# A change to a kernel

A Trainium2 kernel in raw Bass for eight cores. Each change is traced through the code before it is run; then its result is given, and at the end why.

## The inputs

From the reference program:

~~~python
kernel_name = 'mk_adj_resnorm_d2_adj_r2_e01957'
_drawn_inputs = setup_inputs
def setup_inputs(seed: int=0):
    np.random.seed(seed)
    _w = jnp.asarray
    def _rec_inputs():
        import jax
        import jax.numpy as jnp
        _gk = jax.random.key(seed)
        x = -0.0002928 + 1 * jax.random.normal(jax.random.fold_in(_gk, 1), (2048, 512), jnp.float32)
        _a = jax.random.bernoulli(jax.random.fold_in(_gk, 2), 0.000976562, (2048, 2048))
        _a = jnp.logical_or(_a, jnp.swapaxes(_a, -1, -2))
        _a = jnp.logical_or(_a, jnp.eye(2048, dtype=bool))
        _af = _a.astype(jnp.float32)
        adj = _af
        return (x, adj)
    x, adj = _rec_inputs()
    def _L0_gnn_setup():
        import jax, jax.numpy as jnp
        import numpy as np
        N = 2048
        D_IN = 512
        H = 16
        DH = D_IN // H
        ALPHA = 0.2
        MASK_VAL = -65500.0
        key = jax.random.key(seed)
        ks = jax.random.split(key, 7)
        x = jax.random.normal(ks[0], (N, D_IN), dtype=jnp.float32)
        adj = jax.random.randint(ks[1], (N, N), 0, 2).astype(jnp.float32)
        s = 1.0 / np.sqrt(D_IN)
        W_seq = jax.random.normal(ks[2], (D_IN, D_IN), dtype=jnp.float32) * s
        a1 = jax.random.normal(ks[3], (DH,), dtype=jnp.float32) / np.sqrt(DH)
        a2 = jax.random.normal(ks[4], (DH,), dtype=jnp.float32) / np.sqrt(DH)
        W_out = jax.random.normal(ks[5], (D_IN, D_IN), dtype=jnp.float32) * s
        b_out = jax.random.normal(ks[6], (D_IN,), dtype=jnp.float32) * 0.01
        return {'x': x, 'adj': adj, 'W_seq': W_seq, 'a1': a1, 'a2': a2, 'W_out': W_out, 'b_out': b_out}
    _L0_gnn_all = _L0_gnn_setup()
    _L0_gnn_in = {k: v for k, v in _L0_gnn_all.items() if k in ('W_seq', 'a1', 'a2', 'W_out', 'b_out')}
    del _L0_gnn_all
    def _L1_gnn_setup():
        import jax, jax.numpy as jnp
        import numpy as np
        N = 4096
        IN_FEATURES = 512
        OUT_FEATURES = 512
        key = jax.random.key(seed)
        k_x, k_adj, k_w, k_b = jax.random.split(key, 4)
        x = jax.random.normal(k_x, (N, IN_FEATURES), dtype=jnp.float32)
        adj = jax.random.uniform(k_adj, (N, N), dtype=jnp.float32)
        stdv = 1.0 / np.sqrt(OUT_FEATURES)
        weight = jax.random.uniform(k_w, (IN_FEATURES, OUT_FEATURES), dtype=jnp.float32, minval=-stdv, maxval=stdv)
        bias = jax.random.uniform(k_b, (OUT_FEATURES,), dtype=jnp.float32, minval=-stdv, maxval=stdv)
        return {'x': x, 'adj': adj, 'weight': weight, 'bias': bias}
    _L1_gnn_all = _L1_gnn_setup()
    _L1_gnn_in = {k: v for k, v in _L1_gnn_all.items() if k in ('weight', 'bias')}
    del _L1_gnn_all
    return {'x': x, 'adj': adj, 'L0_gnn_W_seq': _L0_gnn_in['W_seq'], 'L0_gnn_a1': _L0_gnn_in['a1'], 'L0_gnn_a2': _L0_gnn_in['a2'], 'L0_gnn_W_out': _L0_gnn_in['W_out'], 'L0_gnn_b_out': _L0_gnn_in['b_out'], 'L1_gnn_weight': _L1_gnn_in['weight'], 'L1_gnn_bias': _L1_gnn_in['bias']}
def setup_inputs(seed=0):
    import zlib
    import numpy as np
    out = dict(_drawn_inputs(seed))
    spreads = {}
    factors = {'L0_gnn_b_out': 3.896, 'L1_gnn_bias': 3.878}
    for name, (base, spread) in spreads.items():
        noise = np.random.default_rng([zlib.crc32(name.encode()), seed]).standard_normal(out[name].shape)
        drawn = base * np.exp(spread * noise) if base else spread * noise
        out[name] = jnp.asarray(drawn.astype(out[name].dtype))
    for name, factor in factors.items():
        out[name] = (out[name] * factor).astype(out[name].dtype)
    return out
~~~

## The kernel

This version passes the check below. Parts that the changes do not touch are left out, as marked.

~~~python
import numpy as np
import concourse.bass as bass
from concourse import mybir
from contextlib import ExitStack
P = 128
N = 2048
D = 512
H = 16
DH = D // H
T = N // P
KC = D // P
CORES = 8
OWN = N // CORES
OT = OWN // P
# ... lines 15 to 17 left out
RT = NR // P
# ... lines 19 to 25 left out
BATCHES = [(2, 4), (4, 6), (6, 8)]
# ... lines 27 to 33 left out
FIRST_MIXED = 3
# ... lines 35 to 40 left out
TABLE = D + 2 * H
BLOCK = 4
STAGED = 8
AUX = D + OWN
GROUPS = [(0, 4), (4, 8), (8, 12), (12, 14), (14, 15), (15, 16)]
PROJECTIONS = 4
HALVED = (0, 1, 2)
ROWS = 5
LONG_ROW = RT % ROWS
CB = BLOCK * P
NB = N // CB
# ... lines 52 to 60 left out
STEEP = 2.0 ** 40
# ... lines 62 to 69 left out
fp32, fp16 = mybir.dt.float32, mybir.dt.float16
fp8, u8, u32, i32 = mybir.dt.float8e4, mybir.dt.uint8, mybir.dt.uint32, mybir.dt.int32
# ... lines 72 to 78 left out
        self.nc, self.ctx, self.stage, self.sems, self.again = nc, ctx, stage, io["sems"], io["again"]
    def sb(self, name, shape, dt):
        return self.ctx.enter_context(self.nc.sbuf_tensor(name, shape, dt))
    def pb(self, name, shape, dt):
        return self.ctx.enter_context(self.nc.psum_tensor(name, shape, dt))
    def sem(self, name):
        if (self.stage, name) not in self.sems:
            taken = self.again.pop() if self.again else self.nc.alloc_semaphore(f"{self.stage}_{name}")
            self.sems[self.stage, name] = taken
        return self.sems[self.stage, name]
# ... lines 89 to 97 left out
        self.bias = r.sb("bias", [P, 2, D], fp32)
        self.x1 = r.sb("x1_own", [P, OT, D], fp32)
        self.g16 = [r.sb(f"edge_sums_{w}", [P, KC, OWN], fp16) for w in ("h", "l")]
class Lists:
    def __init__(self, nc, ctx, io):
# ... lines 103 to 107 left out
        self.first = r.sb("first", [P, SETS], fp32)
        self.end = r.sb("end", [P, SETS], fp32)
# ... lines 110 to 114 left out
        self.before = r.sb("before", [P, P], fp16)
# ... lines 116 to 120 left out
        self.verdict = r.sb("verdict", [P, 3 + SETS], fp32)
        self.ones_row = r.sb("ones_row", [1, P], fp32)
        self.ones16 = r.sb("ones16", [P, P], fp16)
        self.long_row = r.sb("long_row", [P, RT, P], fp16)
        self.row_scores = r.sb("row_scores", [P, SETS, 2, H], fp32)
# ... lines 126 to 131 stand in the diff
        features, held = KC * 2 * CB, BUFFERS * W * TABLE
        room = r.sb("room", [P, max(held, features + ROWS * ROW + N)], fp32)
        self.nodes = room[:, 0:held].rearrange("p (u k c) -> p u k c", u=BUFFERS, k=W)
        self.features = room[:, 0:features]
        self.from_own = room[:, held:held + RT * OWN // 2].bitcast(fp16).rearrange("p (t n) -> p t n", t=RT)
        xs = self.features.rearrange("p (u k n) -> p u k n", k=KC, u=2)
        self.xs = [xs[:, 0], xs[:, 1], xs[:, 0], self.xr[:, OT:OT + KC]]
        edges = room[:, features:features + ROWS * ROW].rearrange("p (u n) -> p u n", n=ROW)
# ... lines 140 to 144 left out
        self.pad_rows = edges[:, ROWS - 1, 0:TABLE]
        self.node = room[:, features + ROWS * ROW:features + ROWS * ROW + N]
def prepare(nc, kept, lists, io):
    with ExitStack() as ctx:
        r = Room(nc, ctx, "prepare", io)
        sb, pb, sem = r.sb, r.pb, r.sem
# ... lines 151 to 153 left out
        wf = sb("wf", [P, KC, D], fp32)
# ... lines 155 to 163 left out
        w2f = (own16.rearrange("p t n -> p (t n)").bitcast(fp32).rearrange("p (k n) -> p k n", k=KC), wf[:])
# ... lines 165 to 171 stand in the diff
            return late_staged[:, first - STAGED:end - STAGED] if first < T - 1 else last_staged
        ranks = lists.places[:, 0:P]
# ... lines 174 to 181 left out
        before = lists.before
        one_each = sb("one_each", [P, OTHER], fp32)
        flag = sb("flag", [P, OTHER], fp32)
        flag16 = sb("flag16", [P, OTHER + 1], fp16)
# ... lines 186 to 192 stand in the diff
        pad_row = sb("pad_row", [P, RT], fp32)
# ... lines 194 to 210 left out
        long_far = sb("long_far", [P, RT], fp32)
        long_rank = sb("long_rank", [P, RT], fp32)
        long_picks = sb("long_picks", [P, RT, P], fp16)
        long_data = sb("long_data", [P, RT, 2], fp16)
        psq = [pb(f"psq{u}", [P, D], fp32) for u in range(PROJECTIONS)]
# ... lines 216 to 222 stand in the diff
        counts = small[:, 0:OTHER + 1]
        listed_at = small[:, 16:16 + 2 * (RT - OT)].rearrange("p (q c) -> p q c", c=2)
        seen = small[:, 32:32 + OTHER]
        long_counts = small[:, 64:64 + RT + 1]
# ... lines 227 to 229 left out
        x_loaded = [sem(f"x_loaded{b}") for b in range(NB)]
# ... lines 231 to 237 stand in the diff
        w_high = sem("w_high")
        w_split = sem("w_split")
        multiplied = sem("multiplied")
        wa_step = sem("wa_step")
# ... lines 242 to 244 left out
        w2_split = sem("w2_split")
        x_high = sem("x_high")
        x_split = sem("x_split")
        projected = sem("projected")
# ... lines 249 to 255 stand in the diff
        rank_step = sem("rank_step")
# ... lines 257 to 260 left out
        idx_ready = sem("idx_ready")
        degreed = sem("degreed")
        searched = sem("searched")
        long_step = sem("long_step")
        long_counted = sem("long_counted")
        long_picked = sem("long_picked")
# ... lines 267 to 278 left out
        def splits(blocks):
            return blocks + len([b for b in HALVED if b < blocks])
        block = ctx.enter_context(nc.Block())
        @block.sync
        def _(sp):
            def load_x(b):
                if b == 2:
                    sp.wait_ge(x_split, splits(1))
# ... lines 287 to 290 left out
            sp.dma_start(wf[:], split_rows("w_seq")).then_inc(w_loaded, 16)
# ... lines 292 to 296 left out
            load_x(3)
# ... lines 298 to 319 stand in the diff
            for m in (before, ids, kept.idf, kept.idb, lists.ones16, lists.ones_row, one_each):
# ... lines 321 to 326 left out
            for at, value in ((lists.pad_rows[:, 0:H], 0.0), (lists.pad_rows[:, H:2 * H], NONE),
# ... lines 328 to 350 left out
            for at, count in ((most[:, 0:OT], CHUNKS[0]), (most[:, OT:RT - 1], W), (most[:, RT - 1:RT], CHUNKS[RT - 1])):
                nc.gpsimd.memset(at, float(count * P)).then_inc(consts_ready, 1)
# ... lines 353 to 367 left out
            def fetch_edges(t):
                if t >= ROWS:
                    pool.wait_ge(degreed, t - ROWS + 1)
                    pool.wait_ge(searched, t - ROWS + 1)
                if t == ROWS - 1:
                    pool.wait_ge(pad_in, 16)
                nc.gpsimd.indirect_dma_start(rows[t % ROWS], None, io["adj"],
                                             bass.IndirectOffsetOnAxis(ap=idx[:, t:t + 1], axis=0)
                                             ).then_inc(edges_in[t % ROWS], 16)
# ... lines 377 to 389 stand in the diff
            nc.gpsimd.indirect_dma_start(rows[LONG_ROW], None, io["adj"],
                                         bass.IndirectOffsetOnAxis(ap=idx[:, LONG:LONG + 1], axis=0)
                                         ).then_inc(lists.long_edges_in, 16)
        @block.scalar
        def _(act):
            def x_cut(b):
                act.wait_ge(x_loaded[b], 16)
                if b >= 2:
                    act.wait_ge(projected, BLOCK * (b - 1))
                    act.wait_ge(scored, BLOCK * (b - 1))
                for c in np.split(np.arange(CB), 2 if b in HALVED else 1):
                    at = slice(c[0], c[-1] + 1)
                    nc.scalar.activation(xp[0][:, :, b % 2, at], xs[b][:, :, at], ACT.Copy).then_inc(x_high, 1)
            def stage(t):
                act.wait_ge(projected, t + 1)
# ... lines 405 to 411 stand in the diff
                act.wait_ge(scored, t + 1)
                nc.scalar.activation(sc[:, t].rearrange("p s h -> p (s h)"), psc[t % 2][:], ACT.Copy, scale=1.0 / UP)
                nc.scalar.activation(staged(t, t + 1)[:, 0, 0:2 * H], psc[t % 2][:], ACT.Copy, scale=1.0 / UP
                                     ).then_inc(tile_scored, 1)
            def count(t):
                if t < OT:
                    act.wait_ge(own_edges_in[t], 16)
                else:
                    act.wait_ge(edges_in[t % ROWS], 16 * ((t - OT) // ROWS + 1))
                    act.wait_ge(wa_step, KC)
# ... lines 422 to 425 left out
            def w2_cut(m):
                act.wait_ge(w2_loaded[m], 16)
                nc.scalar.activation(kept.w16[m][0][:], w2f[m], ACT.Copy, scale=UP).then_inc(w2_high[m], 1)
# ... lines 429 to 431 left out
            for k in range(0, KC, 2):
                nc.scalar.activation(wp16[0][:, k:k + 2, 0:D], wf[:, k:k + 2], ACT.Copy, scale=UP).then_inc(w_high, 1)
# ... lines 434 to 465 left out
        def _(dve):
# ... lines 467 to 513 left out
            def spread_rows(t):
                at = lists.spreads[:, BASE[t] * P:(BASE[t] + CHUNKS[t]) * P]
                dve.wait_ge(offset_step, 4)
                dve.wait_ge(listing, 1)
                dve.wait_ge(w2_split, 1)
                nc.vector.tensor_scalar(at, lists.places[:, 0:CHUNKS[t] * P], lists.end[:, t:t + 1], None,
                                        ALU.is_lt).then_inc(spread_step, 1)
                dve.wait_ge(spread_step, t + 1)
                nc.vector.scalar_tensor_tensor(at, lists.places[:, 0:CHUNKS[t] * P], lists.first[:, t:t + 1], at,
                                               ALU.is_ge, ALU.mult).then_inc(spread_made, 1)
# ... lines 524 to 559 left out
            for t in range(OTHER):
                nc.vector.tensor_scalar(picks[:, t, :], ranks, in_row[:, t:t + 1], None,
                                        ALU.is_equal).then_inc(picked, 1)
# ... lines 563 to 566 left out
            nc.vector.scalar_tensor_tensor(pad_row[:, OT:RT], listed_at[:, :, 1], 0.0, lists.elsewhere[:, OT:RT, 0],
                                           ALU.is_equal, ALU.mult).then_inc(idx_step, 1)
            nc.vector.scalar_tensor_tensor(pad[:, OT:RT], listed_at[:, :, 1], 0.0, empty_row[:, OT:RT],
                                           ALU.is_equal, ALU.mult).then_inc(idx_step, 1)
            dve.wait_ge(idx_step, 1)
            nc.vector.tensor_tensor(idx[:, OT:RT], listed_at[:, :, 0], pad_row[:, OT:RT], ALU.add).then_inc(idx_ready, 1)
# ... lines 573 to 577 left out
            nc.vector.tensor_tensor(idx_aux[:, OT:RT], listed_at[:, :, 0], pad[:, OT:RT], ALU.add).then_inc(idx_ready, 1)
# ... lines 579 to 581 left out
            dve.wait_ge(wa_step, KC)
# ... lines 583 to 590 left out
            search(4)
            search(5)
# ... lines 593 to 600 stand in the diff
                                    ALU.add).then_inc(long_step, 1)
            dve.wait_ge(degreed, RT)
            nc.vector.scalar_tensor_tensor(is_long[:], degree[:], float(K), listed[:], ALU.is_gt,
                                           ALU.mult).then_inc(long_step, 1)
            dve.wait_ge(long_step, 2)
            nc.vector.tensor_copy(long16[:, 0:RT], is_long[:]).then_inc(long_step, 1)
# ... lines 607 to 612 stand in the diff
                                           ALU.is_equal, ALU.mult).then_inc(list_step, 1)
            dve.wait_ge(list_step, 1)
            nc.vector.tensor_tensor(chosen[:], spread(lists.one_to_eight[:][:, None, :], [P, 2 * CHUNKS[0], K]),
                                    spread(behind[:][:, :, None], [P, 2 * CHUNKS[0], K]), ALU.is_equal).then_inc(list_step, 1)
            dve.wait_ge(list_step, 3)
            nc.vector.tensor_tensor(chosen[:], chosen[:], own_list[:, :, 0:K], ALU.mult).then_inc(list_step, 1)
            dve.wait_ge(list_step, 4)
            nc.vector.tensor_reduce(column[:], chosen[:], AX.X, ALU.add).then_inc(list_step, 1)
# ... lines 621 to 634 stand in the diff
            nc.vector.scalar_tensor_tensor(long_pad[:], lists.long_last[:], float(N), lists.elsewhere[:, 0, 0:1],
                                           ALU.is_equal, ALU.mult).then_inc(unused, 1)
# ... lines 637 to 640 left out
            nc.vector.tensor_scalar(lists.idx_s1[:, LONG:LONG + 1], long_pad[:], float(TABLE // H), None, ALU.mult)
# ... lines 642 to 644 left out
        def _(pe):
            def x_tile(x, k, t):
                return xp[x][:, k, t // BLOCK % 2, t % BLOCK * P:(t % BLOCK + 1) * P]
            def project(t):
                b = t // BLOCK
                pe.wait_ge(x_split, splits(b) + 1 if b in HALVED and t % BLOCK < BLOCK // 2 else splits(b + 1))
                if t >= PROJECTIONS:
                    pe.wait_ge(tile_staged, t - PROJECTIONS + 1)
# ... lines 653 to 665 left out
            def count_long():
                pe.wait_ge(long_step, 5)
                nc.tensor.matmul(long_counts, before[:], long16[:], start=True, stop=False)
                nc.tensor.matmul(long_counts, lists.ones16[:], long_sofar[:], start=False, stop=True).then_inc(long_counted, 1)
# ... lines 670 to 682 left out
            def list_long():
                pe.wait_ge(long_picked, RT)
                for t in range(RT):
# ... lines 686 to 691 stand in the diff
            pe.wait_ge(w_split, KC // 2)
# ... lines 693 to 696 left out
            for j in range(OTHER):
                for t in range(OT):
                    last = nc.tensor.matmul(seen[:, j:j + 1], own16[:, t, OWN + j * P:OWN + (j + 1) * P],
# ... lines 700 to 713 left out
            for t in range(BLOCK + 1, AHEAD + 1):
                project(t)
            pe.wait_ge(wa_split, 1)
            for t in range(BLOCK):
                score(t)
            project(AHEAD + 1)
            for t in range(BLOCK, 2 * BLOCK):
                score(t)
# ... lines 722 to 733 stand in the diff
        r = Room(nc, ctx, "lists", io)
        sb, pb, sem = r.sb, r.pb, r.sem
        nodes, idx = lists.nodes, lists.idx
        wh, wl = kept.w16[0]
        found2 = sb("found2", [P, K], u32)
# ... lines 739 to 793 left out
        al_high = sem("al_high")
        long_masked = sem("long_masked")
        long_searched = sem("long_searched")
        long_found = sem("long_found")
        long_step = sem("long_step2")
# ... lines 799 to 850 left out
        x_split = sem("x_split")
# ... lines 852 to 857 stand in the diff
        own_z = sem("own_z")
# ... lines 859 to 863 left out
        written = sem("written")
# ... lines 865 to 877 left out
        def mixed_in(n):
            if n == FIRST_MIXED:
                return [t for t in range(RT) if ORDER.index(t) < n]
            return [t for t in range(RT) if ORDER.index(t) == n - 1 >= FIRST_MIXED]
# ... lines 882 to 884 left out
            return kept.x1[:, t, :] if t < OT else x1r[:, t % 2, :]
# ... lines 886 to 895 stand in the diff
                for k in range(edges_of(n)):
                    nc.gpsimd.indirect_dma_start(
                        nodes[:, n % BUFFERS, k, :], None, io["table"],
                        bass.IndirectOffsetOnAxis(ap=lists.edges[:, BASE[ORDER[n]] + k:BASE[ORDER[n]] + k + 1], axis=0)
                    ).then_inc(nodes_in[n % BUFFERS], 16)
            def fetch_scores(s):
                nc.gpsimd.indirect_dma_start(
                    lists.row_scores[:, s, 0, :], None, io["table"].rearrange("n (r h) -> (n r) h", h=H),
# ... lines 904 to 916 left out
            def weigh_last(n):
                pool.wait_ge(e_exp, n + 1)
                for k in range(by_dve(n), edges_of(n)):
                    v = nodes[:, n % BUFFERS, k, 2 * H:TABLE].rearrange("p (h d) -> p h d", h=H)
                    nc.gpsimd.tensor_tensor(v, v, spread(el[:, n % 2, k, :][:, :, None], [P, H, DH]),
                                            ALU.mult).then_inc(last_weighed, 1)
# ... lines 923 to 928 stand in the diff
                if n < SETS:
                    if n >= BUFFERS:
                        pool.wait_ge(set_summed, n - BUFFERS + 1)
# ... lines 932 to 937 stand in the diff
                    fetch(n)
                if n - 2 in HELPED:
                    weigh_last(n - 2)
                if n == SETS + 2:
                    pool.wait_ge(x_split, OT)
                    for t in range(OT):
                        nc.gpsimd.tensor_tensor(kept.x1[:, t], kept.x1[:, t], kept.bias[:, 1, :], ALU.add).then_inc(own_biased, 1)
# ... lines 945 to 950 left out
        def _(act):
# ... lines 952 to 956 left out
            def keep_rows(s):
                j, c = TURNS.index(s), CHUNKS[s]
                act.wait_ge(rows_turned, j + 1)
                nc.scalar.activation(edge_rows[:, BASE[s]:BASE[s] + c, :], turning[j % 2][:, 0:c, :], ACT.Copy).then_inc(rows_ready, 1)
            def x1_high(t):
# ... lines 962 to 965 left out
                nc.scalar.activation(xp[:, u, 0], z[:, u], ACT.Identity, bias=shift[:, u], scale=rs[:, u]).then_inc(x1_ready, 1)
                if t < RT - 1:
                    nc.scalar.activation(x1(t), z[:, u], ACT.Identity, bias=shift[:, u], scale=rs[:, u]).then_inc(x1_ready, 1)
            def high(t):
# ... lines 970 to 973 left out
                nc.scalar.activation(hp[:, u, 0], ht[:, u], ACT.Copy).then_inc(h_high, 1)
# ... lines 975 to 982 left out
            def turned(t):
# ... lines 984 to 986 left out
                nc.scalar.activation(h_t[:, t % 2].rearrange("p w k n -> p (w k n)"),
                                     ph[:].rearrange("p w k n -> p (w k n)"), ACT.Copy).then_inc(h_out, 1)
            keep_rows(0)
            keep_rows(1)
            keep_rows(2)
# ... lines 992 to 1002 stand in the diff
                early, late = ([], mixed_in(n)) if LATE_WEIGHTS < n < HELPED[0] else (mixed_in(n), [])
# ... lines 1004 to 1022 left out
            for u in range(2):
# ... lines 1024 to 1027 left out
                nc.scalar.activation(kept.g16[0][:, 2 * u:2 * u + 2], pg[u][:], ACT.Copy).then_inc(sums_high, 1)
        @block.vector
        def _(dve):
            def guards(first, end):
                base = 4 if first else 0
                if first:
                    dve.wait_ge(s1_in, 16 * (end - first))
# ... lines 1035 to 1046 left out
            def spread_rows(s):
                j = TURNS.index(s) - OT
                at = lists.spreads[:, BASE[s] * P:(BASE[s] + CHUNKS[s]) * P]
                nc.vector.tensor_scalar(at, lists.places[:, 0:CHUNKS[s] * P], lists.end[:, s:s + 1], None,
                                        ALU.is_lt).then_inc(spread_step, 1)
                dve.wait_ge(spread_step, j + 1)
                nc.vector.scalar_tensor_tensor(at, lists.places[:, 0:CHUNKS[s] * P], lists.first[:, s:s + 1], at,
                                               ALU.is_ge, ALU.mult).then_inc(spread_made, 1)
# ... lines 1055 to 1072 left out
            def list_batch(i):
                first, end = BATCHES[i]
# ... lines 1075 to 1116 left out
            def h_low(t):
                dve.wait_ge(h_high, t + 1)
# ... lines 1119 to 1124 stand in the diff
                u = t % 2
                dve.wait_ge(y_exp, t + 1)
                nc.vector.scalar_tensor_tensor(ye[:, u], y[:, u], 0.0, ye[:, u], ALU.max, ALU.add).then_inc(y_elu, 1)
            def add_x(t):
                u = t % 2
                dve.wait_ge(y_elu, t + 1)
                if t < OT:
                    dve.wait_ge(lists.aux_own_in, 16)
                else:
                    dve.wait_ge(lists.aux_listed_in, 16 * (RT - OT))
# ... lines 1135 to 1149 left out
            def x_low(t):
                dve.wait_ge(x1_ready, 2 * t + 2)
                nc.vector.tensor_tensor(xp[:, t % 2, 1], x1(t), xp[:, t % 2, 0], ALU.subtract).then_inc(x_split, 1)
            def find_long():
                dve.wait_ge(lists.long_edges_in, 16)
                nc.vector.scalar_tensor_tensor(lists.rest, lists.node, lists.long_last[:], lists.rows[LONG_ROW],
                                               ALU.is_gt, ALU.mult).then_inc(long_masked, 1)
# ... lines 1157 to 1288 left out
        def _(pe):
# ... lines 1290 to 1488 left out
        self.al = r.sb("al", [P, RT, OWN], fp16)
        self.sums = r.sb("edge_sums", [P, KC, OWN], fp32)
def clear(nc, sems):
    with nc.Block() as block:
        @block.sync
        def _(sp):
            for s in sems:
                sp.sem_clear(s)
def dense_values(nc, kept, ways, io):
    with ExitStack() as ctx:
        r = Room(nc, ctx, "dense_values", io)
        sb, pb, sem = r.sb, r.pb, r.sem
# ... lines 1501 to 1503 left out
        wf = sb("dwf", [P, KC, D], fp32)
# ... lines 1505 to 1509 left out
        psq = [pb(f"dpsq{u}", [P, D], fp32) for u in range(2)]
# ... lines 1511 to 1519 left out
        x_split = sem("x_split")
# ... lines 1521 to 1526 left out
        block = ctx.enter_context(nc.Block())
        @block.sync
        def _(sp):
            sp.dma_start(wf[:], io["w_seq"].rearrange("(k p) n -> p k n", p=P)).then_inc(w_loaded, 16)
            for k in range(KC):
                sp.dma_start(xs[:, k, :], io["x_t"][k * P:(k + 1) * P, :]).then_inc(x_loaded[k], 16)
            sp.wait_ge(scores_out, NB)
            sp.dma_start(io["s1_rows"], s1r[:]).then_inc(scores_in, 16)
            sp.wait_ge(scores_in, 16)
        @block.scalar
        def _(act):
            act.wait_ge(exp_in, 1)
            nc.scalar.activation(F[:, 0], tt[:], ACT.Exp).then_inc(exp_out, 1)
            nc.scalar.activation(F[:, 1], tt[:], ACT.Exp, scale=SLOPE).then_inc(exp_out, 1)
            act.wait_ge(w_loaded, 16)
            nc.scalar.activation(wp16[0][:], wf[:], ACT.Copy, scale=UP).then_inc(w_high, 1)
            for k in range(KC):
                act.wait_ge(x_loaded[k], 16)
                nc.scalar.activation(xp[0][:, k], xs[:, k], ACT.Copy).then_inc(x_high, 1)
            for t in range(T):
                act.wait_ge(scaled, 2 * t + 2)
                nc.scalar.activation(V[:, t, :, 0:CV], vt[:, t % 2].rearrange("p h a c -> p h (a c)"),
                                     ACT.Copy).then_inc(v_high, 1)
        @block.vector
        def _(dve):
# ... lines 1552 to 1582 left out
        def _(pe):
            for b in range(NB):
                for t in range(BLOCK):
                    last = nc.tensor.transpose(pst[b][:, t * P:(t + 1) * P], sc[:, BLOCK * b + t, 0, :], kept.idf[:])
                last.then_inc(scores_turned, 1)
            pe.wait_ge(w_split, 1)
            pe.wait_ge(x_split, KC)
            for t in range(T):
                if t >= 2:
                    pe.wait_ge(scaled, 2 * t - 2)
                for k in range(KC):
                    for m, (x, w) in enumerate(PARTS):
                        last = nc.tensor.matmul(psq[t % 2][:], xp[x][:, k, t * P:(t + 1) * P], wp16[w][:, k, :],
                                                start=(k == 0 and m == 0), stop=(k == KC - 1 and m == 2))
                last.then_inc(projected, 1)
def dense_rows(nc, kept, ways, io, half):
    with ExitStack() as ctx:
        r = Room(nc, ctx, "dense_rows", io)
        sb, pb, sem = r.sb, r.pb, r.sem
# ... lines 1602 to 1617 left out
        block = ctx.enter_context(nc.Block())
        @block.sync
        def _(sp):
            for a in range(2):
                sp.dma_start(ways.s1b[a][:], io["s1_rows"][a:a + 1, half * NR:(half + 1) * NR].to_broadcast([P, NR])
                             ).then_inc(heads_in, 16)
            sp.dma_start(alf[:], io["own_cols"][half * NR:(half + 1) * NR, :].rearrange("(t p) i -> p t i", p=P)
                         ).then_inc(al_in, 16)
            for t in range(RT):
                if t >= 2:
                    sp.wait_ge(edges_cast, t - 1)
                n = (half * RT + t) * P
                sp.dma_start(at[:, t % 2], io["adj"][n:n + P, :]).then_inc(edges_in[t % 2], 16)
            sp.wait_ge(heads_in, 32)
        @block.gpsimd
        def _(pool):
            pool.wait_ge(al_in, 16)
            nc.gpsimd.tensor_copy(ways.al[:], alf[:])
            for t in range(RT):
                pool.wait_ge(edges_in[t % 2], 16 * (t // 2) + 16)
                if t >= 2:
                    pool.wait_ge(edges_turned, 2 * (t - 1))
                nc.gpsimd.tensor_copy(ab[:, t % 2], at[:, t % 2]).then_inc(edges_cast, 1)
        @block.scalar
        def _(act):
            act.wait_ge(row_step, 4)
            nc.scalar.activation(ea[:], ea[:], ACT.Exp).then_inc(row_exp, 1)
            for t in range(RT):
                for f in range(2):
                    act.wait_ge(edges_turned, 2 * t + f + 1)
                    nc.scalar.activation(adjT[:, t, f * (T // 2):(f + 1) * (T // 2), :], pat[f][:], ACT.Copy,
                                         scale=float(FP8_ONE)).then_inc(edges_out, 1)
        @block.vector
        def _(dve):
            nc.vector.tensor_tensor(t1[:], kept.sc[:, half * RT:(half + 1) * RT, 0, :],
                                    spread(kept.G[:, None, H:2 * H], [P, RT, H]), ALU.add).then_inc(row_step, 1)
            dve.wait_ge(row_step, 1)
            nc.vector.scalar_tensor_tensor(lr[:], t1[:], SLOPE, t1[:], ALU.mult, ALU.max).then_inc(row_step, 1)
            dve.wait_ge(row_step, 2)
            nc.vector.tensor_tensor(ea[:, :, 0], t1[:], lr[:], ALU.subtract).then_inc(row_step, 1)
            nc.vector.scalar_tensor_tensor(ea[:, :, 1], t1[:], SLOPE, lr[:], ALU.mult, ALU.subtract).then_inc(row_step, 1)
            dve.wait_ge(row_exp, 1)
            nc.vector.tensor_copy(AB[:, :, 0], ea[:, :, 0])
            nc.vector.tensor_scalar(AB[:, :, 1], ea[:, :, 1], -1.0, None, ALU.mult)
        @block.tensor
        def _(pe):
            for t in range(RT):
                pe.wait_ge(edges_cast, t + 1)
                for f in range(2):
                    if t:
                        pe.wait_ge(edges_out, 2 * (t - 1) + f + 1)
                    for b in range(T // 2):
                        c = (f * (T // 2) + b) * P
                        last = nc.tensor.transpose(pat[f][:, b, :], ab[:, t % 2, c:c + P], kept.idb[:])
                    last.then_inc(edges_turned, 1)
def dense_way(nc, kept, io):
    sems, halves = io["sems"], ("dense_rows", "dense_attend", "dense_finish")
# ... lines 1675 to 1686 left out
def dense_attend(nc, ways, io, half):
    with ExitStack() as ctx:
        r = Room(nc, ctx, "dense_attend", io)
        sb, pb, sem = r.sb, r.pb, r.sem
# ... lines 1691 to 1723 left out
        block = ctx.enter_context(nc.Block())
        @block.sync
        def _(sp):
            for h in range(2, H):
                sp.wait_ge(masked, NCH * (h - 1))
                sp.dma_start(s1b[h % 2][:], io["s1_rows"][h:h + 1, half * NR:(half + 1) * NR].to_broadcast([P, NR])
                             ).then_inc(head_in[h % 2], 16)
        @block.scalar
        def _(act):
# ... lines 1733 to 1741 left out
            for h in range(H):
# ... lines 1743 to 1746 left out
                for c in range(NCH):
                    for j in range(CH * c + CH // 2, CH * (c + 1)):
                        ins = nc.scalar.activation(edge[a][:, j, :].bitcast(fp8), s1b[a][:], ACT.Sigmoid,
                                                   bias=S2[:, h, 1, j:j + 1], scale=STEEP, saturate=False)
# ... lines 1751 to 1755 left out
        def _(dve):
# ... lines 1757 to 1794 left out
        def _(pe):
# ... lines 1796 to 1821 left out
        def _(pool):
            def join_plain(it):
                pool.wait_ge(plain_out, 3 * it + 3)
                nc.gpsimd.tensor_tensor(plain[:], asum[:, :, 0:C], asum[:, :, C:CV], ALU.add).then_inc(plain_joined, 1)
                pool.wait_ge(plain_joined, it + 1)
                nc.gpsimd.tensor_tensor(plain[:], plain[:], spread(AB[:, it, 1, :][:, :, None], [P, H, C]),
                                        ALU.mult).then_inc(plain_step, 1)
                pool.wait_ge(plain_step, 2 * it + 1)
                nc.gpsimd.tensor_tensor(hid[:, it], hid[:, it], plain[:], ALU.subtract).then_inc(plain_step, 1)
                pool.wait_ge(plain_step, 2 * it + 2)
            nc.gpsimd.memset(hid[:], 0.0).then_inc(joined, 1)
            pool.wait_ge(joined, 1)
            for it in range(RT):
                if it:
                    join(pool, nc.gpsimd, 2 * it - 1)
                    join_plain(it - 1)
                join(pool, nc.gpsimd, 2 * it)
            join_plain(RT - 1)
def dense_finish(nc, kept, ways, io, half):
    with ExitStack() as ctx:
        r = Room(nc, ctx, "dense_finish", io)
        sb, pb, sem = r.sb, r.pb, r.sem
        hid, al, idb = ways.hid, ways.al, kept.idb
# ... lines 1845 to 1871 left out
        first = OT if half == 0 else 0
        def x1(t):
            return kept.x1[:, t, :] if t < first else x1r[:, t % 2, :]
        block = ctx.enter_context(nc.Block())
        @block.sync
        def _(sp):
            for t in range(RT):
                sp.dma_start(xr[:, t, :], io["x_rows"][(half * RT + t) * P:(half * RT + t + 1) * P, :]).then_inc(x_in[t], 16)
        @block.gpsimd
        def _(pool):
# ... lines 1882 to 1904 left out
        def _(act):
# ... lines 1906 to 1942 left out
        def _(dve):
# ... lines 1944 to 1989 left out
        def _(pe):
# ... lines 1991 to 2020 left out
def write_own(nc, kept, io):
    with ExitStack() as ctx:
        r = Room(nc, ctx, "write", io)
        sb, pb, sem = r.sb, r.pb, r.sem
# ... lines 2025 to 2034 left out
        consts_set, xb_ready, mixed, z_ready, stats_ready, var_ready, eps_added, rstd_ready, o_ready, \
            written = (sem(n + "_own") for n in (
                "consts_set", "xb_ready", "mixed", "z_ready", "stats_ready", "var_ready",
                "eps_added", "rstd_ready", "o_ready", "written"))
        block = ctx.enter_context(nc.Block())
        @block.sync
        def _(sp):
            for t in range(OT):
                sp.wait_ge(o_ready, t + 1)
                sp.dma_start(io["out"][t * P:(t + 1) * P, :], y[:, t]).then_inc(written, 16)
            sp.wait_ge(written, 16 * OT)
        @block.gpsimd
        def _(pool):
            nc.gpsimd.memset(consts[:, 0:1], EPS).then_inc(consts_set, 1)
            nc.gpsimd.memset(consts[:, 1:2], -0.5).then_inc(consts_set, 1)
            for t in range(OT):
                nc.gpsimd.tensor_tensor(xb[:, t], kept.x1[:, t], kept.bias[:, 1, :], ALU.add).then_inc(xb_ready, 1)
            pool.wait_ge(consts_set, 2)
            for t in range(OT):
                pool.wait_ge(var_ready, t + 1)
                nc.gpsimd.tensor_tensor(ve[:, t], mv[:, t, 1:2], consts[:, 0:1], ALU.add).then_inc(eps_added, 1)
                pool.wait_ge(eps_added, t + 1)
                nc.gpsimd.tensor_tensor(rs[:, t], ve[:, t], consts[:, 1:2], ALU.pow).then_inc(rstd_ready, 1)
        @block.vector
        def _(dve):
            for t in range(OT):
                dve.wait_ge(mixed, t + 1)
                dve.wait_ge(xb_ready, t + 1)
                nc.vector.scalar_tensor_tensor(z[:, t], po[t][:], 1.0 / UP, xb[:, t], ALU.mult, ALU.add).then_inc(z_ready, 1)
                dve.wait_ge(z_ready, t + 1)
                nc.vector.bn_stats(st[:, t], z[:, t]).then_inc(stats_ready, 1)
                dve.wait_ge(stats_ready, t + 1)
                nc.vector.bn_aggr(mv[:, t], st[:, t]).then_inc(var_ready, 1)
            for t in range(OT):
                dve.wait_ge(rstd_ready, t + 1)
                nc.vector.tensor_scalar(y[:, t], z[:, t], mv[:, t, 0:1], rs[:, t], ALU.subtract,
                                        ALU.mult).then_inc(o_ready, 1)
        @block.tensor
        def _(pe):
            for t in range(OT):
                for k in range(KC):
                    for m, (x, w) in enumerate(PARTS):
# ... lines 2077 to 2082 stand in the diff
    nc = bass.Bass("TRN2", target_bir_lowering=False)
    io = {name: nc.dram_tensor(name, shape, fp32, kind="ExternalInput").ap() for name, shape in INPUTS.items()}
    io["out"] = nc.dram_tensor("out", [OWN, D], fp32, kind="ExternalOutput").ap()
    io["table"] = nc.dram_tensor("table", [N + P, TABLE], fp32, kind="Internal").ap()
    io["s1_rows"] = nc.dram_tensor("s1_rows", [H, N], fp32, kind="Internal").ap()
    io["sems"], io["again"] = {}, []
    with ExitStack() as ctx:
        kept = Kept(nc, ctx, io)
        with ExitStack() as short:
            lists = Lists(nc, short, io)
            prepare(nc, kept, lists, io)
# ... lines 2094 to 2104 stand in the diff
    x, adj = np.asarray(x), np.asarray(adj)
    biases = np.concatenate([np.asarray(L0_gnn_b_out), np.asarray(L1_gnn_bias)])
    shared = {"w_seq": L0_gnn_W_seq, "a12": np.concatenate([np.asarray(L0_gnn_a1), np.asarray(L0_gnn_a2)]),
              "w_out": L0_gnn_W_out, "w_gcn": L1_gnn_weight, "biases": np.tile(biases, (P, 1))}
    shared = {name: np.ascontiguousarray(np.asarray(a)) for name, a in shared.items()}
    in_maps = []
    for c in range(CORES):
# ... lines 2112 to 2114 left out
        aux = np.concatenate([np.concatenate([x_c, own_cols], axis=1), np.zeros((P, AUX), x.dtype)])
# ... lines 2116 to 2119 left out
~~~

## The check

Each version is built for the chip and then run in the instruction-level simulator with its race detector on. The run must end, and the outputs must be finite and agree with the reference within bounds. A version can fail by a data race, a semaphore race, a deadlock, NaN or inf, wrong values, a read of memory that it has not written, or a refusal by the build. The simulator fills memory that was never written with NaN and refuses most reads of bytes that still belong to an earlier tile.

## Change 1, to the kernel above

~~~diff
--- before.py
+++ after.py
@@ -126,6 +126,8 @@
         self.aux = r.sb("aux_rows", [P, RT, AUX], fp32)
         self.xr = self.aux[:, :, 0:D]
         self.al = self.aux[:, :, D:AUX]
+        self.idx_aux = r.sb("idx_aux", [P, RT], u32)
+        self.table_in = r.sem("table_in")
         self.aux_own_in = r.sem("aux_own_in")
         self.aux_listed_in = r.sem("aux_listed_in")
         self.long_edges_in = r.sem("long_edges_in")
@@ -165,7 +167,7 @@
         picks = lists.spreads[:, 0:OTHER * P].rearrange("p (t r) -> p t r", r=P)
         early_staged = sb("staged", [P, STAGED, TABLE], fp32)
         late_staged = lists.features[:, 0:(T - 1 - STAGED) * TABLE].rearrange("p (u c) -> p u c", c=TABLE)
-        last_staged = wf[:].rearrange("p k n -> p (k n)")[:, 0:TABLE].rearrange("p (u c) -> p u c", u=1)
+        last_staged = lists.pad_rows.rearrange("p (u c) -> p u c", u=1)
         def staged(first, end):
             if first < STAGED:
                 return early_staged[:, first:end]
@@ -186,7 +188,7 @@
         sofar = sb("sofar", [P, OTHER + 1], fp16)
         far = sb("far", [P, OTHER], fp32)
         rank = sb("rank", [P, OTHER], fp32)
-        idx_aux = sb("idx_aux", [P, RT], u32)
+        idx_aux = lists.idx_aux
         empty_row = lists.empty_row
         warm = sb("warm", [P, 2], fp32)
         pad = sb("pad", [P, RT], fp32)
@@ -216,7 +218,7 @@
         psc = [pb(f"psc{u}", [P, 2 * H], fp32) for u in range(2)]
         small = pb("small", [P, BANK], fp32)
         turns = pb("turns", [P, BANK], fp32)
-        plong = turns[:].bitcast(fp16).rearrange("p (t n) -> p t n", t=RT)
+        plong = psq[0][:].bitcast(fp16).rearrange("p (t n) -> p t n", t=RT)
         own_list = turns[:, 0:2 * CHUNKS[0] * COLUMNS].rearrange("p (c n) -> p c n", n=COLUMNS)
         own_sums = turns[:, BANK // 2:BANK // 2 + 2 * OT].rearrange("p (a t) -> p a t", a=2)
         other_sums = psc[0][:, 0:2 * (RT - OT)].rearrange("p (a t) -> p a t", a=2)
@@ -231,7 +233,6 @@
         own_edges_in = [sem(f"own_edges_in{t}") for t in range(OT)]
         edges_in = [sem(f"edges_in{u}") for u in range(ROWS)]
         w2_loaded = [sem(f"w2_loaded{m}") for m in range(2)]
-        bias_loaded = sem("bias_loaded")
         filled = sem("filled")
         warmed = sem("warmed")
         consts_ready = sem("consts_ready")
@@ -249,7 +250,6 @@
         tile_staged = sem("tile_staged")
         scored = sem("scored")
         tile_scored = sem("tile_scored")
-        table_in = sem("table_in")
         seen_counted = sem("seen_counted")
         flag_step = sem("flag_step")
         counted = sem("counted")
@@ -298,22 +298,17 @@
             sp.wait_ge(pad_filled, 3)
             sp.dma_start(io["table"][N:N + P, :], lists.pad_rows).then_inc(pad_in, 16)
             load_x(2)
-            sp.dma_start(kept.bias[:].rearrange("p m n -> p (m n)"), io["biases"]).then_inc(bias_loaded, 16)
             sp.wait_ge(seen_counted, 1)
             sp.dma_start(w2f[0], split_rows("w_out")).then_inc(w2_loaded[0], 16)
             sp.wait_ge(w_split, KC // 2)
             sp.wait_ge(multiplied, 2 * KC)
             sp.dma_start(w2f[1], split_rows("w_gcn")).then_inc(w2_loaded[1], 16)
-            sp.wait_ge(wa_step, KC)
-            sp.dma_start(lists.aux[:, 0:OT, :], io["aux"][0:OWN, :].rearrange("(t p) n -> p t n", p=P)
-                         ).then_inc(lists.aux_own_in, 16)
             table = io["table"].rearrange("(t p) c -> p t c", p=P)
             for first, end in GROUPS:
                 sp.wait_ge(tile_staged, end)
                 sp.wait_ge(tile_scored, end)
-                sp.dma_start(table[:, first:end, :], staged(first, end)).then_inc(table_in, 16)
-            sp.wait_ge(table_in, 16 * len(GROUPS))
-            sp.wait_ge(bias_loaded, 16)
+                sp.dma_start(table[:, first:end, :], staged(first, end)).then_inc(lists.table_in, 16)
+            sp.wait_ge(lists.table_in, 16 * (len(GROUPS) - 1))
         @block.gpsimd
         def _(pool):
             nc.gpsimd.memset(warm[:, 0:1], 0.0).then_inc(warmed, 1)
@@ -377,13 +372,6 @@
             pool.wait_ge(idx_ready, 1)
             for t in range(OT, RT):
                 fetch_edges(t)
-            pool.wait_ge(idx_ready, 2)
-            pool.wait_ge(wa_step, KC)
-            pool.wait_ge(x_split, splits(NB))
-            for t in range(OT, RT):
-                nc.gpsimd.indirect_dma_start(lists.aux[:, t, :], None, io["aux"],
-                                             bass.IndirectOffsetOnAxis(ap=idx_aux[:, t:t + 1], axis=0)
-                                             ).then_inc(lists.aux_listed_in, 16)
             pool.wait_ge(long_idx, 1)
             pool.wait_ge(degreed, RT)
             pool.wait_ge(searched, RT)
@@ -405,7 +393,7 @@
                 if t == STAGED:
                     act.wait_ge(x_split, splits(3))
                 if t == T - 1:
-                    act.wait_ge(w2_split, 2)
+                    act.wait_ge(searched, ROWS)
                 nc.scalar.activation(staged(t, t + 1)[:, 0, 2 * H:TABLE], psq[t % PROJECTIONS][:], ACT.Copy, scale=1.0 / UP
                                      ).then_inc(tile_staged, 1)
             def stage_scores(t):
@@ -593,8 +581,6 @@
             degrees(0, OT)
             search(6)
             offsets(0, OT, own_sums)
-            for t in range(OT):
-                spread_rows(t)
             search(7)
             degrees(OT, RT)
             nc.vector.tensor_scalar(long_data[:, :, 1], found[:, :, K - 1], -1.0, float(N), ALU.mult,
@@ -607,6 +593,16 @@
             nc.vector.tensor_tensor_scan(long_sofar[:, 1:RT + 1], one_each[:, 0:RT], is_long[:], 0.0, ALU.mult,
                                          ALU.add).then_inc(long_step, 1)
             nc.vector.tensor_scalar(long_far[:], is_long[:], -NEVER, NEVER, ALU.mult, ALU.add).then_inc(long_step, 1)
+            for t in range(OT):
+                spread_rows(t)
+            dve.wait_ge(long_counted, 1)
+            dve.wait_ge(long_step, 5)
+            nc.vector.tensor_tensor(long_rank[:], long_counts[:, 0:RT], long_far[:], ALU.add).then_inc(long_step, 1)
+            nc.vector.tensor_scalar(lists.verdict[:, 1:2], long_counts[:, RT:RT + 1], float(P), None, ALU.is_gt)
+            dve.wait_ge(long_step, 6)
+            for t in range(RT):
+                nc.vector.tensor_scalar(long_picks[:, t, :], ranks, long_rank[:, t:t + 1], None,
+                                        ALU.is_equal).then_inc(long_picked, 1)
             dve.wait_ge(list_out, 1)
             nc.vector.tensor_tensor(behind[:], lists.own_place[:], own_list[:, :, K], ALU.subtract).then_inc(list_step, 1)
             nc.vector.scalar_tensor_tensor(spare[:], own_list[:, :, K + 1], 0.0, spread(empty_row[:, 0:1], [P, 2 * CHUNKS[0]]),
@@ -621,14 +617,6 @@
             dve.wait_ge(list_step, 5)
             nc.vector.tensor_tensor(lists.edges[:, 0:2 * CHUNKS[0]], column[:], spare[:], ALU.add).then_inc(list_step, 1)
             offsets(OT, RT, other_sums)
-            dve.wait_ge(long_counted, 1)
-            dve.wait_ge(long_step, 5)
-            nc.vector.tensor_tensor(long_rank[:], long_counts[:, 0:RT], long_far[:], ALU.add).then_inc(long_step, 1)
-            nc.vector.tensor_scalar(lists.verdict[:, 1:2], long_counts[:, RT:RT + 1], float(P), None, ALU.is_gt)
-            dve.wait_ge(long_step, 6)
-            for t in range(RT):
-                nc.vector.tensor_scalar(long_picks[:, t, :], ranks, long_rank[:, t:t + 1], None,
-                                        ALU.is_equal).then_inc(long_picked, 1)
             dve.wait_ge(long_listed, 1)
             nc.vector.tensor_scalar(lists.long_last[:], long_at[:, 1:2], -1.0, float(N), ALU.mult, ALU.add).then_inc(unused, 1)
             dve.wait_ge(unused, 1)
@@ -686,6 +674,7 @@
                     last = nc.tensor.matmul(long_at, long_picks[:, t, :], long_data[:, t, :], start=(t == 0),
                                             stop=(t == RT - 1))
                 last.then_inc(long_listed, 1)
+                pe.wait_ge(tile_staged, T - BLOCK + 1)
                 for t in range(RT):
                     last = nc.tensor.transpose(plong[:, t, :], long_picks[:, t, :], kept.idb[:])
                 last.then_inc(long_turned, 1)
@@ -722,12 +711,12 @@
             for t in range(2 * BLOCK, T):
                 project(t)
                 score(t)
-                if t == T - 2:
+                if t == T - BLOCK:
                     prefix(0, OT, own_sums)
+            count_long()
             list_own()
             pe.wait_ge(tile_scored, T)
             prefix(OT, RT, other_sums)
-            count_long()
             list_long()
 def attend_lists(nc, kept, lists, io):
     with ExitStack() as ctx:
@@ -852,6 +841,7 @@
         gathered = sem("gathered")
         first_sums = sem("first_sums")
         sums_high = sem("sums_high")
+        bias_loaded = sem("bias_loaded")
         sums_low = sem("sums_low")
         own_biased = sem("own_biased")
         own_mixed = sem("own_mixed")
@@ -886,10 +876,12 @@
         block = ctx.enter_context(nc.Block())
         @block.sync
         def _(sp):
+            sp.dma_start(lists.aux[:, 0:OT, :], io["aux"][0:OWN, :].rearrange("(t p) n -> p t n", p=P)
+                         ).then_inc(lists.aux_own_in, 16)
+            sp.dma_start(kept.bias[:].rearrange("p m n -> p (m n)"), io["biases"]).then_inc(bias_loaded, 16)
             for t in range(OT):
                 sp.wait_ge(own_ready, t + 1)
                 sp.dma_start(io["out"][t * P:(t + 1) * P, :], y_own[:, t]).then_inc(written, 16)
-            sp.wait_ge(written, 16 * OT)
         @block.gpsimd
         def _(pool):
             def fetch(n):
@@ -923,6 +915,7 @@
             for c, value in enumerate((EPS, -0.5, -1.0)):
                 nc.gpsimd.memset(consts[:, c:c + 1], value).then_inc(consts_set, 1)
             pool.wait_ge(consts_set, 3)
+            pool.wait_ge(lists.table_in, 16 * len(GROUPS))
             for n in range(SETS + RSTD_AT + 1):
                 for t in mixed_in(n - RSTD_AT):
                     rstd(t)
@@ -932,6 +925,10 @@
                     if ORDER[n] == LONG:
                         for t in list(range(OT, RT)) + [LONG]:
                             fetch_scores(t)
+                        for t in range(OT, RT):
+                            nc.gpsimd.indirect_dma_start(lists.aux[:, t, :], None, io["aux"],
+                                                         bass.IndirectOffsetOnAxis(ap=lists.idx_aux[:, t:t + 1], axis=0)
+                                                         ).then_inc(lists.aux_listed_in, 16)
                         pool.wait_ge(listed_chunks, 2)
                     elif ORDER[n] >= OT:
                         pool.wait_ge(listed_chunks, (1, 3, 4)[(ORDER[n] - OT) // 2])
@@ -992,11 +989,12 @@
             keep_rows(3)
             edge_exp(0)
             keep_rows(LONG)
-            act.wait_ge(lists.aux_own_in, 16)
-            act.wait_ge(lists.aux_listed_in, 16 * (RT - OT))
-            act.wait_ge(long_masked, 1)
-            nc.scalar.activation(lists.from_own, lists.al, ACT.Copy).then_inc(al_high, 1)
             for n in SLOTS:
+                if n == FIRST_MIXED:
+                    act.wait_ge(lists.aux_own_in, 16)
+                    act.wait_ge(lists.aux_listed_in, 16 * (RT - OT))
+                    act.wait_ge(long_masked, 1)
+                    nc.scalar.activation(lists.from_own, lists.al, ACT.Copy).then_inc(al_high, 1)
                 if n - 1 == ORDER.index(LONG):
                     act.wait_ge(set_summed, n)
                     nc.scalar.activation(part[:, 0], bank(n - 1)[:], ACT.Copy).then_inc(part_high, 1)
@@ -1119,6 +1117,7 @@
                 nc.vector.tensor_tensor(hp[:, t % 2, 1], ht[:, t % 2], hp[:, t % 2, 0], ALU.subtract).then_inc(h_split, 1)
             def biased(t):
                 dve.wait_ge(mixed, t + 1)
+                dve.wait_ge(bias_loaded, 16)
                 nc.vector.scalar_tensor_tensor(y[:, t % 2], pm[:], 1.0 / UP, kept.bias[:, 0, :], ALU.mult,
                                                ALU.add).then_inc(y_ready, 1)
             def elu(t):
@@ -2077,6 +2076,11 @@
                         last = nc.tensor.matmul(po[t][:], kept.g16[x][:, k, t * P:(t + 1) * P], (wh, wl)[w][:, k, :],
                                                 start=(k == 0 and m == 0), stop=(k == KC - 1 and m == 2))
                 last.then_inc(mixed, 1)
+def result_landed(nc, io):
+    with nc.Block() as block:
+        @block.sync
+        def _(sp):
+            sp.wait_ge(io["sems"]["lists", "written"], 16 * OT)
 INPUTS = {"x_t": [D, N], "x_rows": [N, D], "adj": [N, N], "aux": [N + P, AUX], "own_cols": [N, OWN], "w_seq": [D, D],
           "a12": [2 * DH], "w_out": [D, D], "w_gcn": [D, D], "biases": [P, 2 * D]}
 def build_program():
@@ -2094,11 +2098,12 @@
             attend_lists(nc, kept, lists, io)
         dense = nc.values_load(kept.dense[0:1, 0:1])
         with nc.If(dense > 0):
-            nc.all_engine_barrier()
+            result_landed(nc, io)
             dense_way(nc, kept, io)
             io["again"] = [s for (stage, name), s in io["sems"].items() if stage == "dense_finish"]
             clear(nc, io["again"])
             write_own(nc, kept, io)
+        result_landed(nc, io)
     return nc
 def kernel(x, adj, L0_gnn_W_seq, L0_gnn_a1, L0_gnn_a2, L0_gnn_W_out, L0_gnn_b_out, L1_gnn_weight, L1_gnn_bias):
     from concourse.bass_utils import run_bass_kernel_spmd
~~~

### Trace

1. The hunks in order.
 - Lists: `idx_aux` ([P, RT] u32) and `table_in` move here.
 - `last_staged` moves from `wf` to `lists.pad_rows`.
 - `plong` moves from bank `turns` to `psq[0]`.
 - `bias_loaded` leaves prepare.
 - SP in prepare: the bias and own aux loads go; the last wait becomes `16 * (len(GROUPS) - 1)`.
 - Pool in prepare: the aux gathers go, with waits on `idx_ready` 2, `wa_step` and `x_split`.
 - ACT `stage(15)`: `w2_split` 2 becomes `searched` ROWS.
 - DVE: `spread_rows` is later and the long ranking earlier. PE: a `tile_staged` wait, prefix at t = 12, `count_long` before `list_own`.
 - attend_lists: aux and bias loads on SP, no `written` wait; Pool waits `table_in` 96 and gathers aux; the ACT `al` copy moves to n = 3; `biased` waits for bias.
 - `result_landed` is added and called twice.

2. `last_staged`. `pad_rows` is `edges[:, ROWS - 1, 0:TABLE]`, row buffer 4, used first for the pad store and then by the gather for t = 4. Can `stage(15)` overwrite it too early? `fetch_edges(4)` waits `pad_in` 16, and `searched` 5 covers t = 0..4. The next user of slot 4 would be t = 9, which does not exist: gathers go to t = 7 if RT is 8 (the last BATCHES end), and LONG uses slot 3. `count` runs on ACT itself; where `count(4)` stands in its queue is left out.

3. Does the `searched` wait lock ACT against DVE? `search(4)` needs the t = 4 edges, which need `idx_ready` 1 and `pad_in`. Neither printed source depends on `stage(15)`. No cycle is visible.

4. `plong` in `psq[0]`. Eight tiles of 128 fp16 are 2048 bytes, exactly one bank. Tiles 0, 4, 8, 12 use it; the last is t = 12. `pe.wait_ge(tile_staged, T - BLOCK + 1)` is 13, so ACT has read tile 12. Tiles 13 to 15 use the other three banks. The PE/ACT bank question is closed by that wait.

5. PE and DVE order. DVE posts `long_step` 1 (long_data), 2 (is_long), 3 (long16), 4 (scan), 5 (long_far), then `spread_rows`, then waits `long_counted`. PE now runs `count_long` (needs 5) before `list_own`. DVE reaches `list_out` only after `long_picked`, while PE reaches `list_long` only after `list_own` and the second prefix. Value 5 is posted before DVE blocks, so `count_long` runs, DVE continues, and the waits unwind. `long_rank` posts 6, which matches the wait.

6. Could PE write bank `turns` in `list_own` while DVE reads `own_sums` in it? `offsets(0, OT, own_sums)` precedes `spread_rows` on DVE, which waits `offset_step` 4 before making the spreads. The wait inside `list_own` is left out, but spreads are its operand. The prefix at t = 12 instead of 14 needs own degrees earlier; DVE prints `degrees(0, OT)` after `search(5)`. The t = 5 gather waits only for `degreed` 1 and `searched` 1. ACT's order of counts against stages is left out, and no printed line makes a cycle.

7. Aux move. Earlier waits protected overlaid x buffers (`xs[3]` is part of `xr`). They now fall behind the end of prepare's block, whose consumers have finished. `idx_aux` is written by DVE in prepare and read by Pool in the next block; the same passage already carries `lists.idx_s1[:, LONG:LONG + 1]`, written with no increment. That shows the crossing in use; how the block orders its engines is not printed.

8. Does the ACT wait at n = 3 deadlock on aux gathers issued when `ORDER[n] == LONG`? ORDER is left out. The scores of every listed set are fetched in that branch, so LONG stands before those sets, after the OT = 2 own sets: index 2. Pool gets there needing at most its `consts_set`, the six table stores and earlier sums. `from_own` lies in `room`, and `long_masked` still precedes the copy.

9. Bias. `biased` waits `bias_loaded` 16 on DVE. Pool's `kept.bias[:, 1, :]` read waits `x_split` OT, which DVE posts in `x_low` after `biased` ran. That chain orders it.

10. `written`. Room's stage is "lists", so the key `("lists", "written")` exists after attend. Two stores give 32, and both waits ask for all 32. `clear` in the printed branch takes `dense_finish` semaphores only. `y_own` gets no new owner before the first `result_landed` on the dense path; `write_own` stores to `out` afterwards.

11. The table stores. SP issues six DMAs, groups (0,4), (4,8), (8,12), (12,14), (14,15), (15,16), each adding 16 to the one `lists.table_in`, with no wait on it between them. Total 96. Then `sp.wait_ge(lists.table_in, 16 * (len(GROUPS) - 1))` asks for 80. Is 80 necessarily the first five? All six are already issued when SP reaches it. The Trainium skill's page on DMA bandwidth and descriptors states that completion is not FIFO per issuing engine, that data descriptors on one queue may finish writing out of order, and that a wait below the full total on a semaphore shared by in-flight DMAs can be filled by a later DMA's early engine increments. Five of six complete, group 6 among them, also gives 80.

12. Does something else guard what the 80 was meant to guard? It releases `early_staged`, source of groups 1 and 2, which is allocated in prepare's context and ends there. attend_lists allocates its own SBUF afterwards. Pool's `pool.wait_ge(lists.table_in, 16 * len(GROUPS))` orders Pool's gathers, and nodes in `room`, with all six. SP, ACT, DVE and PE have no printed full wait before their first writes, such as ACT's `keep_rows(0)`. The removed line asked for 96, where only one set of increments sufficed. Other loads in the printed code avoid this shape: `x_loaded[b]`, `own_edges_in[t]` and `w2_loaded[m]` have one semaphore per transfer, and `written` is awaited in full.

13. Weighing. Moved buffers, banks and PE/DVE waits close on printed lines, apart from unseen ACT order. The standing fault is step 11: the wait for 80 can be met by different increments of six unordered DMAs. It comes before any data conflict that it might allow. The doubt is whether the detector takes stores of one queue as completing in order; then the wait would name the first five and the version would pass. The forecast is a semaphore race on `table_in` at the end of prepare.

Verdict before the run: it fails with a semaphore race (chance of passing: 42 in 100).

### Result

The version failed with a semaphore race.

~~~text
SemaphoreRace: SP (I-80) waits for semaphore $100 lists_table_in >= 80, which can be met by SP (I-64) (incremented it to 16), SP (I-67) (incremented it to 32), SP (I-70) (incremented it to 48), SP (I-73) (incremented it to 64), SP (I-76) (incremented it to 80) and also by SP (I-67) (incremented it to 32), SP (I-70) (incremented it to 48), SP (I-73) (incremented it to 64), SP (I-76) (incremented it to 80), SP (I-79) (incremented it to 96): on hardware the wait may pass after either.
~~~

## Trying a fix

Step 11 already names this fault. `$100 lists_table_in` gets 16 from each of six stores, 96 in all. I-80 waits for 80, which I-64 to I-76 can supply, or I-67 to I-79 without I-64. The last store needs a semaphore of its own; the wait for 80 then covers exactly the other five, and Pool waits for both.

~~~diff
--- before.py
+++ after.py
@@ -129,4 +129,5 @@
         self.idx_aux = r.sb("idx_aux", [P, RT], u32)
         self.table_in = r.sem("table_in")
+        self.last_table_in = r.sem("last_table_in")
         self.aux_own_in = r.sem("aux_own_in")
         self.aux_listed_in = r.sem("aux_listed_in")
@@ -308,5 +309,6 @@
                 sp.wait_ge(tile_staged, end)
                 sp.wait_ge(tile_scored, end)
-                sp.dma_start(table[:, first:end, :], staged(first, end)).then_inc(lists.table_in, 16)
+                stored = lists.table_in if end < T else lists.last_table_in
+                sp.dma_start(table[:, first:end, :], staged(first, end)).then_inc(stored, 16)
             sp.wait_ge(lists.table_in, 16 * (len(GROUPS) - 1))
         @block.gpsimd
@@ -916,5 +918,6 @@
                 nc.gpsimd.memset(consts[:, c:c + 1], value).then_inc(consts_set, 1)
             pool.wait_ge(consts_set, 3)
-            pool.wait_ge(lists.table_in, 16 * len(GROUPS))
+            pool.wait_ge(lists.table_in, 16 * (len(GROUPS) - 1))
+            pool.wait_ge(lists.last_table_in, 16)
             for n in range(SETS + RSTD_AT + 1):
                 for t in mixed_in(n - RSTD_AT):
~~~

`lists.table_in` now totals 80, so SP's wait counts every increment, and only the store from `lists.pad_rows`, which outlives prepare, stays in flight. Pool still waits for all six before any gather. One more semaphore is taken. The remaining risk is a fault that the first one hid: ACT's order of `count(4)` against `stage(15)`, or a left-out early write over `pad_rows`. A pass is the likelier outcome. Chance of passing: 83 in 100.

The patched version passed the check.

The run confirms the cause and the patch cures it: five increments make the 80 that SP awaits, and the sixth store has its own count. The patched version was not run on a chip. The patch costs one more semaphore and keeps what the change set out to do there: the last store may still cross the end of prepare. The pass does not prove Pool's repeated wait for 80 to be needed.

## Why change 1 failed

A wait below the total of a shared semaphore does not say which transfers have landed when the increment it leaves out is ordered neither after the wait nor after the increments it counts. The sixth store is issued before the wait, and nothing orders its early engine increments after all those of the first five. The Trainium skill's page on DMA bandwidth and descriptors gives the ground: completion is not FIFO per issuing engine, and a later transfer's early engine increments can fill the count. Before the change, SP's wait for the full total protected these lines.

On a chip the wait may pass while an early store still reads `early_staged`, which belongs to prepare's `ExitStack` and may be given to attend_lists buffers. Whether table rows could then be wrong was not run, and the addresses are not printed.

The trace in hindsight. Step 11 decided it, and its numbers recount correctly. Step 13's doubt, whether stores of one queue count as completing in order, is settled: they do not. Step 12 is incomplete: "source of groups 1 and 2" is true of `early_staged`, but with `STAGED` 8 groups (8,12), (12,14) and (14,15) read `late_staged` in `lists.features`, which the wait for five stores also guards. Steps 6 and 12 rested on left-out ACT and PE lines; step 8 inferred `ORDER` without seeing it. Step 1 leaves out that change 1 also removed `nc.all_engine_barrier()` from the dense branch. The patched version keeps that removal and the moves of steps 2 to 10, and it passed, so none of them raised a failure in this check.

To carry over. When a wait on a semaphore shared by several DMAs in flight is lowered below their full total, check whether another subset of the issued transfers can reach the same count. If one can, give the transfer left out of the wait a semaphore of its own, or order its increment after the wait or after the increments that the wait counts.
